# A change to a kernel

A Trainium2 kernel in Tile for eight cores. Each change is traced through the code before it is run; then its result is given, and at the end why.

## The inputs

From the reference program:

~~~python
kernel_name = 'mk_rec_standalone_d1_rec_r8_2b2dd8'
_drawn_inputs = setup_float32
def setup_float32(seed: int=0):
    np.random.seed(seed)
    _w = jnp.asarray
    def _rec_inputs():
        import jax
        import jax.numpy as jnp
        _rk = jax.random.key(0)
        r_features = jax.random.uniform(jax.random.fold_in(_rk, 1), (1024, 2, 5128), jnp.float32, 0.0, 1)
        r_stm = 0.00782532 + 1.00527 * jax.random.normal(jax.random.fold_in(_rk, 2), (1024, 2, 1), jnp.float32)
        return (r_features, r_stm)
    r_features, r_stm = _rec_inputs()
    def _L0_rec_setup():
        import jax, jax.numpy as jnp
        import numpy as np
        B, P, NUM_FEATURES, M = (512, 2, 5128, 512)
        key = jax.random.key(0)
        ks = jax.random.split(key, 8)
        return {'features': jax.random.uniform(ks[0], (B, P, NUM_FEATURES), dtype=jnp.float32), 'stm': jax.random.normal(ks[1], (B, P, 1), dtype=jnp.float32), 'W_ft': jax.random.normal(ks[2], (M, NUM_FEATURES), dtype=jnp.float32) * 0.01, 'b_ft': jax.random.normal(ks[3], (M,), dtype=jnp.float32) * 0.01, 'W1': jax.random.normal(ks[4], (32, 2 * M), dtype=jnp.float32) * 0.05, 'b1': jax.random.normal(ks[5], (32,), dtype=jnp.float32) * 0.05, 'W2': jax.random.normal(ks[6], (1, 32), dtype=jnp.float32) * 0.1, 'b2': jax.random.normal(ks[7], (1,), dtype=jnp.float32) * 0.1}
    _L0_rec_all = _L0_rec_setup()
    _L0_rec_in = {k: v for k, v in _L0_rec_all.items() if k in ('W_ft', 'b_ft', 'W1', 'b1', 'W2', 'b2')}
    del _L0_rec_all
    return {'r_features': r_features, 'r_stm': r_stm, 'L0_rec_W_ft': _L0_rec_in['W_ft'], 'L0_rec_b_ft': _L0_rec_in['b_ft'], 'L0_rec_W1': _L0_rec_in['W1'], 'L0_rec_b1': _L0_rec_in['b1'], 'L0_rec_W2': _L0_rec_in['W2'], 'L0_rec_b2': _L0_rec_in['b2']}
def setup_float32(seed=0):
    import zlib
    import numpy as np
    out = dict(_drawn_inputs(seed))
    spreads = {}
    factors = {'L0_rec_b_ft': 2.797}
    for name, (base, spread) in spreads.items():
        noise = np.random.default_rng([zlib.crc32(name.encode()), seed]).standard_normal(out[name].shape)
        drawn = base * np.exp(spread * noise) if base else spread * noise
        out[name] = jnp.asarray(drawn.astype(out[name].dtype))
    for name, factor in factors.items():
        out[name] = (out[name] * factor).astype(out[name].dtype)
    return out
def setup_inputs():
    return {k: jnp.asarray(v).astype(jnp.bfloat16) for k, v in setup_float32(0).items()}
~~~

## The kernel

This version passes the check below.

~~~python
import contextlib
from concourse import bass, mybir
from concourse.replica_groups import get_hbm_peer
ALU = mybir.AluOpType
AF = mybir.ActivationFunctionType
BF = mybir.dt.bfloat16
F32 = mybir.dt.float32
ET = mybir.EngineType
HALF = 256
K = 2564
KS = 256
KREM = 4
BLK = 64
KN = KS + KREM
KQ = (K - KN) // 4
CHUNKS = (4, 5)
WPARTS = ((0, 1), (1, 1), (2, 1), (3, 1)), ((0, 2), (2, 2))
def input_shard_spec():
    pair = ("core_a", "core_b")
    return {"r_features": (pair, None, "hbm"), "r_stm": (pair, None, None), "L0_rec_W_ft": (None, "hbm")}
def kernel(tc, ins, outs):
    nc = tc.nc
    F = ins["r_features"][:, :, :].rearrange("b p k -> (b p) k")
    W = ins["L0_rec_W_ft"]
    Wg = W[:, :].rearrange("(g r) k -> r g k", r=32)
    W1 = ins["L0_rec_W1"]
    with tc.sbuf_pool(name="sb", bufs=1) as sb, tc.psum_pool(name="ps", bufs=1) as ps:
        accs = [ps.tile([128, 2, HALF], F32, name=f"accs{h}") for h in range(2)]
        acck = [ps.tile([128, HALF], F32, name=f"acck{m}") for m in range(4)]
        tps = [ps.tile([128, HALF], F32, name=f"tps{i}") for i in range(2)]
        cols = [slice(0, 192), slice(192, 256)]
        last_k = [acck[3][:, 0:192], tps[1][:, 0:64]]
        warm = sb.tile([128, 512], BF, name="warm")
        ident = sb.tile([128, 128], BF, name="ident")
        wn = sb.tile([128, 4, KN], BF, name="wn")
        fn = sb.tile([128, 4, KN], BF, name="fn")
        wnr = sb.tile([128, 2, 2, 2, 32], BF, name="wnr")
        fnr = sb.tile([128, 2, 128], BF, name="fnr")
        wnT = [[sb.tile([128, 256], BF, name=f"wnT{h}_{k}") for k in range(2)] for h in range(2)]
        fnT = [sb.tile([128, 2, 256], BF, name=f"fnT{k}") for k in range(2)]
        XF, XW, TF, TW = [], [], [], []
        for c, nb in enumerate(CHUNKS):
            spans = [(b, min(2, nb - b)) for b in range(0, nb, 2)]
            XF.append([sb.tile([128, 8, nb * BLK], BF, name=f"xf{c}_{h}") for h in range(2)])
            XW.append({(m, t): sb.tile([128, 4 * t, nb * BLK], BF, name=f"xw{c}_{m}") for m, t in WPARTS[c]})
            TF.append([[(b, n, sb.tile([128, n, 256, 2], BF, name=f"tf{c}_{h}_{b}"))
                        for b, n in (((0, 1), (1, 1), (2, 2)) if (c, h) == (0, 1) else spans)] for h in range(2)])
            TW.append([[(b, n, sb.tile([128, n, 128, 2], BF, name=f"tw{c}_{m}_{b}")) for b, n in (spans if c == 0 and m < 3 or m == 0 else [(0, nb)])] for m in range(4)])
        bias = sb.tile([128, 4], BF, name="bias")
        biasf = sb.tile([128, 4], F32, name="biasf")
        trf = sb.tile([128, 256], BF, name="trf")
        trw = sb.tile([128, 256], BF, name="trw")
        TS = [sb.tile([128, n, 256, 2], BF, name=f"ts{b}") for b, n, _ in TF[1][1]]
        x1 = sb.tile([128, 8, 32], BF, name="x1")
        t1 = sb.tile([128, 8, 32], BF, name="t1")
        stmb = sb.tile([128, HALF], BF, name="stmb")
        b1r = sb.tile([1, 32], BF, name="b1r")
        ones = sb.tile([1, 128], BF, name="ones")
        scr = sb.tile([1, 128], BF, name="scr")
        w2b = sb.tile([128, 33], BF, name="w2b")
        send = sb.tile([128, 4, HALF], BF, name="send")
        recvs = [sb.tile([128, HALF], BF, name=f"recvs{i}") for i in range(2)]
        recv = sb.tile([128, 4, HALF], BF, name="recv")
        z = [sb.tile([128, HALF], F32, name=f"z{m}") for m in range(4)]
        u = [send[:, 0, :]] + [sb.tile([128, HALF], BF, name=f"u{m}")[:] for m in range(1, 4)]
        l1x = [sb.tile([128, HALF], BF, name=f"l1x{m}") for m in range(4)]
        l2 = sb.tile([128, 33], BF, name="l2")
        prod = sb.tile([128, 33], BF, name="prod")
        col = sb.tile([128, 32], BF, name="col")
        mine = sb.tile([128, 32], BF, name="mine")
        every = sb.tile([4, 8, 32], BF, name="every")
        l1ps = tps[0][:, 0:32]
        order = {ET.PE, ET.DVE, ET.SP, ET.Activation}
        with (
            contextlib.ExitStack() as stack,
            nc.allow_non_contiguous_dma(reason="small parameter loads"),
        ):
            stack.enter_context(tc.manual_schedule(engines=order))
            nc.vector.memset(warm[:], 0.0)
            nc.gpsimd.memset(ident[:], 1.0)
            nc.gpsimd.affine_select(out=ident[:], in_=ident[:], compare_op=ALU.is_equal, fill=0.0, base=0,
                                    pattern=[[-1, 128]], channel_multiplier=1)
            nc.vector.memset(fnr[:], 0.0)
            nc.vector.memset(wnr[:], 0.0)
            def load_w(eng, c, part, c0, n, qs=range(4)):
                m, t = part
                for q in qs:
                    s = KN + KQ * q + c0
                    eng.dma_start(out=XW[c][part][32 * q:32 * q + 32, :, :], in_=Wg[:, 4 * m:4 * (m + t), s:s + n])
            def load_f(c, h, c0, n):
                src = F[bass.ds(offs[h], HALF), :].rearrange("(g r) k -> r g k", r=32)
                for q in range(4):
                    s = KN + KQ * q + c0
                    nc.sync.dma_start(out=XF[c][h][32 * q:32 * q + 32, :, :], in_=src[:, :, s:s + n])
            def natural(x):
                return x[:, 0:KN].rearrange("(t p) k -> p t k", p=128)
            for t in range(2):
                nc.scalar.dma_start(out=fn[:, 2 * t:2 * t + 2, 0:KN], in_=natural(F[256 * t:256 * t + 256, :]))
            for eng, t in ((nc.gpsimd, 0), (nc.scalar, 2)):
                eng.dma_start(out=wn[:, t:t + 2, 0:KN], in_=natural(W[128 * t:128 * t + 256, :]))
            vpar = nc.vector.snap(nc.vector.partition_id() % 2)
            slots = [nc.vector.snap(256 - vpar * 256), nc.vector.snap(vpar * 256)]
            gslots = [nc.vector.snap(64 - vpar * 64), nc.vector.snap(vpar * 64)]
            n = CHUNKS[0] * BLK
            par = nc.sync.snap(nc.sync.partition_id() % 2)
            offs = [nc.sync.snap(HALF - par * HALF), nc.sync.snap(par * HALF)]
            load_w(nc.scalar, 0, (0, 1), 0, n, (2, 3))
            nc.scalar.copy(scr[:], ident[0:1, :])
            for part in WPARTS[0]:
                load_w(nc.gpsimd, 0, part, 0, n, (0, 1))
                if part[0] == 0:
                    for t, x in ((ones, 1.0), (l2, 1.0), (col, 0.0)):
                        nc.gpsimd.memset(t[:], x)
            nc.gpsimd.dma_start(out=bias[:], in_=ins["L0_rec_b_ft"][:].rearrange("(m p) -> p m", p=128))
            load_f(0, 0, 0, n)
            for part in WPARTS[0][1:]:
                load_w(nc.sync, 0, part, 0, n, (2, 3))
            load_f(0, 1, 0, n)
            c0, n = n, CHUNKS[1] * BLK
            load_f(1, 0, c0, n)
            stm = ins["r_stm"][:, :, :].rearrange("b p o -> o (b p)")
            for part in WPARTS[1]:
                load_w(nc.sync, 1, part, c0, n)
                if part[0] == 0:
                    nc.sync.dma_start(out=stmb[:], in_=stm[:, bass.ds(offs[1], HALF)].to_broadcast([128, HALF]))
            load_f(1, 1, c0, n)
            nc.sync.dma_start(out=b1r[:], in_=ins["L0_rec_b1"][:].unsqueeze(0))
            nc.sync.dma_start(out=w2b[:, 0:32], in_=ins["L0_rec_W2"][:, :].to_broadcast([128, 32]))
            nc.sync.dma_start(out=w2b[:, 32:33], in_=ins["L0_rec_b2"][:].unsqueeze(1).to_broadcast([128, 1]))
            started = [set(), set()]
            def mm_s(m, lhsT, rhs):
                h = m // 2
                nc.tensor.matmul(accs[h][:, m % 2, :], lhsT=lhsT, rhs=rhs, start=not started[0] & {h}, stop=False, skip_group_check=True)
                started[0].add(h)
            def mm_k(m, lhsT, rhs, last=False):
                if m == 3:
                    for acc, c in zip(last_k, cols):
                        nc.tensor.matmul(acc, lhsT=lhsT, rhs=rhs[:, c], start=m not in started[1], stop=last, skip_group_check=True)
                    started[1].add(m)
                    return
                nc.tensor.matmul(acck[m][:], lhsT=lhsT, rhs=rhs, start=m not in started[1], stop=last, skip_group_check=True)
                started[1].add(m)
            def flip_pe(banks, src, h, dsts):
                for kt in range(2):
                    off = 256 * kt if len(banks) == 1 else 0
                    out = banks[kt % len(banks)].bitcast(BF)[:, off:off + 256]
                    for t in range(2):
                        nc.tensor.transpose(out[:, 128 * t:128 * t + 128], src[:, 2 * h + t, 128 * kt:128 * kt + 128], ident[:])
                    if len(banks) == 2:
                        nc.vector.tensor_copy(dsts[kt], out)
                if len(banks) == 1:
                    for kt in range(2):
                        nc.vector.tensor_copy(dsts[kt], banks[0].bitcast(BF)[:, 256 * kt:256 * kt + 256])
            def flip_w(banks, h):
                flip_pe(banks, wn, h, [t[:] for t in wnT[h]])
            def flip_f(banks, h):
                flip_pe(banks, fn, h, [t[:].rearrange("p s r -> p (s r)")[:, bass.ds(slots[h], 256)] for t in fnT])
            def flip_rem(bank, src, t):
                nc.tensor.transpose(bank.bitcast(BF)[:, 128 * t:128 * t + 128],
                                    src[:, t], ident[:])
            def spread_f(h):
                nc.vector.tensor_copy(fnr[:, :, bass.ds(gslots[h], 64)].rearrange("p i (g k) -> p i g k", g=2)[:, :, :, 0:KREM],
                                      fn[:, 2 * h:2 * h + 2, KS:KN].unsqueeze(2).to_broadcast([128, 2, 2, KREM]))
            def idle(n):
                for i in range(n):
                    nc.tensor.matmul(acck[3][:], lhsT=warm[:, 0:128], rhs=warm[:, 0:256], start=True, stop=True)
            def flip(dst, src, b, n):
                s = src[:, :, b * BLK:(b + n) * BLK].bitcast(F32).rearrange("p g (b r) -> p b g r", b=n)
                d = dst[:].rearrange("p b n two -> p b (n two)").bitcast(F32).rearrange("p b (g r) -> p b g r", r=32)
                nc.vector.transpose(d, s)
            def mm_nat(mm, h, m):
                for kt in range(2):
                    mm(m, wnT[m // 2][kt][:, 128 * (m % 2):128 * (m % 2) + 128], fnT[kt][:, h, :])
            def flips_w(c, m, spans=slice(None)):
                (first, t), = [p for p in WPARTS[c] if p[0] <= m < p[0] + p[1]]
                flips(TW[c][m][spans], XW[c][first, t][:, 4 * (m - first):4 * (m - first) + 4, :])
            def flips(dst, src):
                for b, n, t in dst:
                    flip(t, src, b, n)
            for h in range(2):
                nc.vector.memset(fnT[0][0:1].rearrange("p s r -> p (s r)")[:, bass.ds(slots[h], 2)], 0.0)
            idle(9)
            for h in range(2):
                spread_f(h)
            flip_f([t[:] for t in acck[0:2]], 0)
            flip_f([t[:] for t in acck[2:4]], 1)
            for i in range(2):
                nc.scalar.copy(wnr[:, i, :, :, 0:KREM], wn[:, i:4:2, KS:KN].unsqueeze(1).to_broadcast([128, 2, 2, KREM]))
            flip_w([t[:] for t in tps], 0)
            flip_w([accs[1][:].rearrange("p a b -> p (a b)")], 1)
            for m in range(2):
                mm_nat(mm_k, 1, m)
            for i in range(2):
                flip_rem(tps[0][:, 0:128], wnr[:].rearrange("p i f g k -> p i (f g k)"), i)
            for i in range(2):
                flip_rem(tps[0][:, 128:256], fnr, i)
            nc.scalar.copy(trw[:], tps[0][:].bitcast(BF)[:, 0:256])
            nc.scalar.copy(trf[:], tps[0][:].bitcast(BF)[:, 256:512])
            for m in range(2, 4):
                mm_nat(mm_k, 1, m)
            for m in range(4):
                mm_nat(mm_s, 0, m)
            def block(tiles, b):
                return next(t[:, b - b0] for b0, n, t in tiles if b0 <= b < b0 + n)
            def bulk(mm, c, h, ms, end=False, scaled=False, blocks=None):
                for m in ms:
                    for b in blocks or range(CHUNKS[c]):
                        tf = TS[b // 2][:, b % 2] if scaled else block(TF[c][h], b)
                        tw = block(TW[c][m], b)
                        for e in range(2):
                            kw = {"last": True} if end and (b + 1, e) == (CHUNKS[c], 1) else {}
                            mm(m, tw[:, :, e], tf[:, :, e], **kw)
            def rem(mm, m, q):
                lo, hi = 32 * q, 32 * q + KREM
                mm(m, trw[lo:hi, 128 * (m % 2):128 * (m % 2) + 128], trf[lo:hi, :])
            flips_w(0, 0)
            flips(TF[0][0], XF[0][0])
            for m in range(1, 4):
                flips_w(0, m)
            flips(TF[0][1], XF[0][1])
            for i in range(2):
                rem(mm_s, i, 0)
                rem(mm_s, 2 + i, 1)
                rem(mm_k, i, 2)
                rem(mm_k, 2 + i, 3)
            bulk(mm_s, 0, 0, range(4))
            for b in range(CHUNKS[0]):
                bulk(mm_k, 0, 1, range(4), blocks=(b,))
            flips(TF[1][0], XF[1][0])
            nc.vector.memset(every[:, 0, 0:2], 0.0)
            cc = stack.enter_context(tc.collective(replica_groups=[list(range(8))], shared_outs=[recv[:], every[:]], sems=2))
            got, done = cc.sems
            nc.gpsimd.tensor_copy(x1[:, 0, 0:2], TF[1][0][0][2][:, 0, 0, :])
            for q in range(4):
                nc.gpsimd.dma_start(out=x1[32 * q:32 * q + 32, :, :], in_=W1[:, :].rearrange("j (t f) -> j t f", t=8)[:, :, 32 * q:32 * q + 32])
            for m in range(2):
                flips_w(1, m)
            nc.scalar.copy(biasf[:], bias[:])
            nc.vector.scalar_tensor_tensor(acck[2][:], acck[2][:], biasf[:, 2:3], stmb[:], op0=ALU.add, op1=ALU.mult)
            flips_w(1, 2)
            for acc, c in zip(last_k, cols):
                nc.vector.scalar_tensor_tensor(acc, acc, biasf[:, 3:4], stmb[:, c], op0=ALU.add, op1=ALU.mult)
            flips_w(1, 3)
            nc.vector.transpose(t1[:].rearrange("p t j -> p (t j)"), x1[:].rearrange("p t j -> p (t j)"))
            flips(TF[1][1], XF[1][1])
            for (b, n, tf), ts in zip(TF[1][1], TS):
                eng = nc.vector if n == 2 else nc.gpsimd
                eng.tensor_tensor(ts[:], tf[:], stmb[:].unsqueeze(1).unsqueeze(3).to_broadcast([128, n, 256, 2]), op=ALU.mult)
            for h in range(2):
                bulk(mm_s, 1, 0, (2 * h, 2 * h + 1))
                nc.scalar.copy(send[:, 2 * h:2 * h + 2, :], accs[h][:, :, :])
            for arm in tc.SwitchCoreId([ET.Pool], n=128):
                peer = get_hbm_peer(arm.pa)
                cc.remote_dma(recv[:], send[:], remote_sem=got, pid=peer.peer_pid, routing_id=peer.peer_routing_id,
                              dma_engine_mask=peer.peer_dma_mask)
            def l1mm(m, last=False):
                for p in range(2):
                    nc.tensor.matmul(l1ps, lhsT=l1x[m][:].rearrange("f (b p) -> f p b", p=2)[:, p, :], rhs=t1[:, 4 * p + m, :],
                                     start=False, stop=last and p == 1)
            def clip(out, x):
                nc.vector.tensor_scalar(out, x, 0.0, 1.0, op0=ALU.max, op1=ALU.min)
            for m in (1, 0, 2):
                bulk(mm_k, 1, 1, (m,), end=True, scaled=m > 1)
                if m == 1:
                    cc.wait_inc(got, 16, acquire=[recv[:]], expected_ns=5000)
                    for i in (1, 0):
                        nc.gpsimd.tensor_tensor(recvs[i][:], recv[:, 2 + i, :], stmb[:], op=ALU.mult)
                    for acc, c in zip(last_k, cols):
                        nc.vector.tensor_tensor(acc, acc, recvs[1][:, c], op=ALU.add)
                if m < 2:
                    nc.vector.scalar_tensor_tensor(z[m][:], acck[m][:], biasf[:, m:m + 1], recv[:, m, :], op0=ALU.add, op1=ALU.add)
            nc.gpsimd.tensor_tensor(u[0], z[0][:], stmb[:], op=ALU.mult)
            nc.vector.tensor_tensor(u[1], z[1][:], stmb[:], op=ALU.mult)
            nc.vector.tensor_tensor(u[2], acck[2][:], recvs[0][:], op=ALU.add)
            clip(l1x[1][:], u[1])
            clip(l1x[2][:], u[2])
            clip(l1x[0][:], u[0])
            for i, (acc, c) in enumerate(zip(last_k, cols)):
                for b in range(CHUNKS[1]):
                    tw = block(TW[1][3], b)
                    for e in range(2):
                        nc.tensor.matmul(acc, lhsT=tw[:, :, e], rhs=TS[b // 2][:, b % 2, c, e], start=False,
                                         stop=(b + 1, e) == (CHUNKS[1], 1), skip_group_check=True)
                clip(l1x[3][:, c], acc)
            nc.tensor.matmul(l1ps, lhsT=ones[:], rhs=b1r[:], start=True, stop=False)
            for m in (1, 2, 0, 3):
                l1mm(m, last=m == 3)
            nc.vector.tensor_scalar(l2[:, 0:32], l1ps, 0.0, 1.0, op0=ALU.max, op1=ALU.min)
            nc.vector.scalar_tensor_tensor(prod[:], l2[:], 1.0, w2b[:], op0=ALU.mult, op1=ALU.mult, accum_out=col[:, 0:1])
            nc.vector.transpose(mine[:], col[:])
            rows = mine[:].rearrange("(q r) f -> q r f", r=32)[:, 0]
            cc.remote_dma_broadcast_einops(every[:], rows, remote_sem=done, repeat="R p f -> S p R f")
            cc.wait_inc(done, 16, acquire=[every[:]])
        nc.sync.dma_start(out=outs[0][:, :].flatten().rearrange("(r q f) -> q r f", r=8, q=4), in_=every[:])
~~~

## The check

Each version is built for the chip and then run in the instruction-level simulator with its race detector on. The run must end, and the outputs must be finite and agree with the reference within bounds. A version can fail by a data race, a semaphore race, a deadlock, NaN or inf, wrong values, a read of memory that it has not written, or a refusal by the build. The simulator fills memory that was never written with NaN and refuses most reads of bytes that still belong to an earlier tile. Tile gives a tile its slot at its first write; tiles of one tag take their slots in the order in which the code first writes them, while other ready work may be reordered; a deadlock over slots is found when the kernel is built. The race detector takes semaphore waits and drains, with what follows from them, as order. Queue order serves between TensorE's matmuls and transposes, except in the row-tile case below; on another engine it does not order a compute instruction's write after an earlier compute instruction's read, whatever the distance. It also counts as data races, when nothing orders them, two engines on one PSUM bank and 32-partition quadrant, reads included; two matmuls from different row tiles of one tiling mode into one bank and quadrant; and two Pool instructions in which different Q7 cores both read or both write the same 16 partitions, the cores being counted from each operand's start partition. A wait on an engine's compute instruction covers its earlier compute instructions. Most reads of SBUF or PSUM bytes last written under another tensor's name are refused, padding included.

## Change 1, to the kernel above

~~~diff
--- before.py
+++ after.py
@@ -106,17 +106,12 @@
             offs = [nc.sync.snap(HALF - par * HALF), nc.sync.snap(par * HALF)]
             load_w(nc.scalar, 0, (0, 1), 0, n, (2, 3))
             nc.scalar.copy(scr[:], ident[0:1, :])
-            for part in WPARTS[0]:
-                load_w(nc.gpsimd, 0, part, 0, n, (0, 1))
-                if part[0] == 0:
-                    for t, x in ((ones, 1.0), (l2, 1.0), (col, 0.0)):
-                        nc.gpsimd.memset(t[:], x)
-            nc.gpsimd.dma_start(out=bias[:], in_=ins["L0_rec_b_ft"][:].rearrange("(m p) -> p m", p=128))
+            load_w(nc.gpsimd, 0, WPARTS[0][0], 0, n, (0, 1))
             load_f(0, 0, 0, n)
             for part in WPARTS[0][1:]:
                 load_w(nc.sync, 0, part, 0, n, (2, 3))
             load_f(0, 1, 0, n)
-            c0, n = n, CHUNKS[1] * BLK
+            c0, n_a, n = n, n, CHUNKS[1] * BLK
             load_f(1, 0, c0, n)
             stm = ins["r_stm"][:, :, :].rearrange("b p o -> o (b p)")
             for part in WPARTS[1]:
@@ -183,6 +178,12 @@
             for h in range(2):
                 spread_f(h)
             flip_f([t[:] for t in acck[0:2]], 0)
+            nc.gpsimd.tensor_copy(XW[0][1, 1][:, 0, 0:2], fnT[0][:, 0, 0:2])
+            for t, x in ((ones, 1.0), (l2, 1.0), (col, 0.0)):
+                nc.gpsimd.memset(t[:], x)
+            for part in WPARTS[0][1:]:
+                load_w(nc.gpsimd, 0, part, 0, n_a, (0, 1))
+            nc.gpsimd.dma_start(out=bias[:], in_=ins["L0_rec_b_ft"][:].rearrange("(m p) -> p m", p=128))
             flip_f([t[:] for t in acck[2:4]], 1)
             for i in range(2):
                 nc.scalar.copy(wnr[:, i, :, :, 0:KREM], wn[:, i:4:2, KS:KN].unsqueeze(1).to_broadcast([128, 2, 2, KREM]))
~~~

### Trace

**Step 1. The hunks.**
- Hunk 1a removes the loop over `WPARTS[0]` on the Pool queue. It also removes the memsets of `ones`, `l2` and `col` inside it and the `bias` load. Only `load_w(nc.gpsimd, 0, WPARTS[0][0], 0, n, (0, 1))` stays, which fills `XW[0][0, 1]`, partitions 0 to 63.
- Hunk 1b keeps the first chunk's width as `n_a`.
- Hunk 2a adds, after the first `flip_f`, a Pool copy that reads `fnT[0][:, 0, 0:2]` and writes `XW[0][1, 1][:, 0, 0:2]`.
- Hunk 2b puts the three memsets, the loads of parts (1,1), (2,1) and (3,1) for q = 0 and 1, and the `bias` load after that copy.

No tile, pool, tag, PSUM bank or collective semaphore is added.

**Step 2. Is `n_a` the right width?** `c0, n_a, n = n, n, CHUNKS[1] * BLK` evaluates its right side with the old n = 4·64 = 256. It gives c0 = 256, n_a = 256, n = 320. The moved loads call `load_w(nc.gpsimd, 0, part, 0, n_a, (0, 1))`, so for q = 0 they read from s = 260 and for q = 1 from s = 260 + 576 = 836, 256 columns each. The destination `XW[0][part]` is [128, 4, 256]. The shapes agree with the removed calls.

**Step 3. Do the moved initialisers still precede their readers?** `ones` is first read in the bias matmul `lhsT=ones[:], rhs=b1r[:]`, `l2` and `col` near the end, and `bias` by `nc.scalar.copy(biasf[:], bias[:])` after the chunk 0 products. All four are written earlier in the code than these reads, under the same names, and Tile makes the waits from that order. The loads for parts 1 to 3 precede `flips_w(0, m)` for m = 1 to 3. Nothing is lost by the move itself.

**Step 4. Is the copy legal for its engine?** Both operands of the copy are SBUF tiles in bf16, with 128 partitions and two elements each; GpSimd is barred from PSUM, and neither operand lies there. The shapes are [128, 2] on both sides. It reads and writes the same sixteen partitions per core. The memsets that follow touch other tiles. No fault of form shows.

**Step 5. Who has written `fnT[0][:, 0, 0:2]` before the copy?** `fnT[0]` is [128, 2, 256], and slice 0 is flat elements 0 to 255. The writers before the copy are two:
- The memsets `nc.vector.memset(fnT[0][0:1]...[:, bass.ds(slots[h], 2)], 0.0)`, which touch partition 0 only, at flat 0:2 and flat 256:258 between them.
- `flip_f(..., 0)`, which writes `bass.ds(slots[0], 256)` over all 128 partitions.

`slots = [256 - vpar * 256, vpar * 256]`, with `vpar` the core id modulo 2.
- Odd core: vpar = 1, slots[0] = 0. `flip_f` with h = 0 writes flat 0 to 255, so elements 0:2 are written on every partition.
- Even core: vpar = 0, slots[0] = 256. `flip_f` with h = 0 writes flat 256 to 511. Flat 0 to 255 is written only by `flip_f` with h = 1, since slots[1] = 0, and that call stands after the copy in the code.

On even cores, elements 0:2 are therefore written on partition 0 alone. Partitions 1 to 127 hold nothing.

**Step 6. Could the second flip come first?** The copy is traced before `flip_f([t[:] for t in acck[2:4]], 1)`. A write that follows a read in program order is held behind it, because Tile tracks write-after-read dependences. The copy does not wait for a later-coded writer. Even if an access history resolved the register-held slices exactly, nothing would make the second flip precede the copy. On four of the eight cores the read finds the NaN fill in 127 partitions.

**Step 7. Does the copied data die under the reload?** The destination is `XW[0][1, 1][:, 0, 0:2]`, all partitions. The loads after it use qs (0, 1):
- q = 0 refills partitions 0 to 31.
- q = 1 refills partitions 32 to 63.

Partitions 64 to 127 belong to q = 2 and 3, and those are loaded by `load_w(nc.sync, 0, part, 0, n, (2, 3))`, coded before the copy. The copy is a later write to the same bytes, so it waits for the loads and then replaces two columns of group 0 there. No later load restores them.

So 64·2 = 128 weights of part (1,1) are overwritten: features on odd cores, NaN on even cores. The data then goes on through `flips_w(0, 1)` into `TW[0][1]` and the chunk 0 products for m = 1, in `accs[0]` and `acck[1]`. Odd cores alone would give finite but wrong sums, features in 0 to 1 standing where weights of about 0.01 belong.

**Step 8. Correction on scope.** Step 6 might suggest a harmless read whose value is discarded. Step 7 shows that half of it survives. On an even core the NaN enters the stationary operand in the first block (b = 0), and one NaN weight spoils a whole output row across the batch columns. `accs[0]` is also sent to the peer, so odd cores receive NaN in `recv[:, 1, :]`.

Whether `clip` with max and min would keep a NaN, the Trainium skill does not say. The NaN is present on the way regardless, already in the copy's own output.

**Step 9. Remaining places: ordering of the late loads.** The Pool queue then issues the loads of part (1,1) after the copy. The copy and the q = 0 and 1 loads write the same bytes, and Tile emits a wait for the write-after-write. The second flip's DVE write after the Pool read likewise gets one. The copy depends on `flip_f` h = 0, which depends on `fn` and `ident` alone, both issued earlier, so no cycle forms. The Pool's later use of `TF[1][0]` in the `x1` copy is unchanged. No race or deadlock appears.

**Step 10. Weighing.** Two faults come from the same line. The wide write destroys weights in partitions 64 to 127 on every core, and the wide read takes never-written bytes on even cores. The second is met first, as soon as the copy runs, on every schedule that Tile allows. The simulator gives those bytes as NaN, so the forecast is a NaN on the way rather than a finite mismatch. A report worded as an unwritten read is the nearest alternative, and wrong values the next.

Verdict before the run: it produces NaN or inf (chance of passing: 3 in 100).

### Result

The version read memory that it had not written, or went out of bounds.

~~~text
concourse.bass_interp.WorkerFailure: Worker process crashed during simulation: 1 (exit code 1), 3 (exit code 1), 5 (exit code 1), 7 (exit code 1)
Worker 1 raised RuntimeError: Attempt to read data for sbuf tensor fnT0_118 (id: 16) accessed memory that's partially uninitialized
(The other workers' errors are in this exception's `raised`, and on stderr.)
~~~

## Trying a fix

Step 5 found it: `fnT0_118` is `fnT[0]`, partly unwritten when the Pool copy reads it. Workers 1, 3, 5, 7 fail where step 5 expects even ids; likely their numbering differs from `partition_id()`. Partition 0, memset in both slots, suits either parity and cures step 7's overwrite too.

~~~diff
--- before.py
+++ after.py
@@ -179,5 +179,5 @@
                 spread_f(h)
             flip_f([t[:] for t in acck[0:2]], 0)
-            nc.gpsimd.tensor_copy(XW[0][1, 1][:, 0, 0:2], fnT[0][:, 0, 0:2])
+            nc.gpsimd.tensor_copy(XW[0][1, 1][0:1, 0, 0:2], fnT[0][0:1, 0, 0:2])
             for t, x in ((ones, 1.0), (l2, 1.0), (col, 0.0)):
                 nc.gpsimd.memset(t[:], x)
~~~

The two memsets write elements 0:2 and 256:258 of partition 0 on every core, so the narrowed read finds written bytes. Its output lies in partition 0, which the q = 0 load of part (1,1) refills afterwards, so every weight survives. The second flip waits for the Pool read, and that read needs only earlier work, so no cycle forms. The remaining risk is a dependence through register-held slices, which weighs little. Chance of passing: 90 in 100.

The patched version passed the check.

The run confirms that partition 0 is written when the copy reads it, but settles nothing about worker numbers; the differing numbering was a guess. It was not run on a chip. The patch cures the unwritten read and, by the code, the overwrite. It gives up the byte overlap that held the q = 1 load of part (1,1). Moving the copy and the Pool loads coded after it behind the second `flip_f`, with the copy's source and destination both cut to partitions `0:64`, is another place to mend; it was not run.

## Why change 1 failed

Most reads, this Pool copy's among them, are sound only if every byte read is written, on every core that runs the read, by code that stands before it. Apart from the two elements per half that the memsets write in partition 0, a fixed slice of `fnT` meets that only once both halves, placed through `slots`, are flipped. Before the change, the first reads of `fnT` were the `mm_nat` matmuls, coded after both `flip_f` calls. On a chip (not run) the copy would also leave foreign values in sync-loaded partitions that no later load replaces.

The trace in hindsight. The faults were found in the trace, but the forecast of NaN was not right: the run refused the read itself. Step 5 decided it.
- Steps 6 and 10 are false: "the read finds the NaN fill" and "The simulator gives those bytes as NaN, so the forecast is a NaN on the way". The read stops before any value is used. For the same reason "NaN on even cores" in step 7 and, in step 8, "On an even core the NaN enters the stationary operand", "odd cores receive NaN" and "The NaN is present on the way regardless, already in the copy's own output" are false for this run: the copy wrote nothing on the cores that stopped.
- Step 9 is false: "depends on `fn` and `ident` alone". The flip also follows the `fnT` memsets; no cycle results.
- The "even cores" of step 5 follow the code's `vpar`; the message lists odd workers, and the mapping stays open.

Step 7's second fault is absent from the patched version, whose copy writes partition 0 alone.

To carry over. When a copy is added only to order later loads, check for each value of a core-dependent offset that its source is already written there, and that every destination byte it overwrites is reloaded before a later read that needs the loaded value.
